# A change to a kernel

A Trainium2 kernel in raw Bass. Each change is traced through the code before it is run; then its result is given, and at the end why.

## The inputs

The reference program's inputs, by name, type and shape:

~~~text
L0_attn_x: float32 [1, 2048, 512]
L0_attn_w_qkv: float32 [1536, 512]
L0_attn_b_qkv: float32 [1536]
L0_attn_w_out: float32 [512, 512]
L0_attn_b_out: float32 [512]
L0_ffn_gate_W_packed: int32 [4096, 256]
L0_ffn_gate_scales: float32 [4096, 16]
L0_ffn_up_W_packed: int32 [4096, 256]
L0_ffn_up_scales: float32 [4096, 16]
L0_ffn_down_W_packed: int32 [512, 2048]
L0_ffn_down_scales: float32 [512, 128]
~~~

## The kernel

This version passes the check below. Parts that the changes do not touch are left out, as marked.

~~~python
from contextlib import ExitStack
import concourse.bass as bass
from concourse import mybir
ALU = mybir.AluOpType
ACT = mybir.ActivationFunctionType
AX = mybir.AxisListType
F32 = mybir.dt.float32
F32R = mybir.dt.float32r
F16 = mybir.dt.float16
BF16 = mybir.dt.bfloat16
I32 = mybir.dt.int32
P = 128
TOKENS = 2048
D = 512
KT = D // P
TB = 512
NTB = TOKENS // TB
# ... lines 18 to 21 left out
NPIECE = 3
GATE, UP, DOWN = 0, 1, 2
FP4_BLOCK = 32
SCALE_ROWS = 8
# ... lines 26 to 33 stand in the diff
GELU_A = 0.044715
GELU_C = 0.7978845608028654
FFN_BACK = CODE * CODE * CODE * 0.25
MASKED = -1e30
def f32(ap):
    return ap.bitcast(F32)
def cols(i, n):
    return slice(i * n, (i + 1) * n)
def split_products(pe, out, w_high, w_low, x_high, x_low, first, last):
    pe.matmul(out, w_high, x_high, start=first, stop=False, skip_group_check=True)
    pe.matmul(out, w_high, x_low, start=False, stop=False, skip_group_check=True)
    return pe.matmul(out, w_low, x_high, start=False, stop=last, skip_group_check=True)
QUARTERS = TB // P
def quarter(j):
    return slice(j * HD, (j + 1) * HD)
class NormConstants:
    def __init__(self, nc, ctx):
        self.averager = ctx.enter_context(nc.sbuf_tensor("averager", [P, HD], F32))
        self.eps = ctx.enter_context(nc.sbuf_tensor("eps", [P, 1], F32))
        self.spreaders = ctx.enter_context(nc.sbuf_tensor("spreaders", [P, QUARTERS, P], F32))
        self.mean = ctx.enter_context(nc.sbuf_tensor("mean", [P, P], F32))
        self.std = ctx.enter_context(nc.sbuf_tensor("std", [P, P], F32))
        self.ready = ctx.enter_context(nc.semaphore("constants_ready"))
    def fill(self, dve):
# ... lines 58 to 61 left out
        for j in range(QUARTERS):
            dve.memset(self.spreaders[j * HD:j * HD + 1, j, :], 1.0).then_inc(self.ready, 1)
    def wait(self, engine):
        engine.wait_ge(self.ready, 3 + QUARTERS)
class Norm:
    def __init__(self, nc, ctx, tag, x, x_high, x_low, centred, squares, constants, mean_bank, var_bank, x_loaded):
        def sem(name):
            return ctx.enter_context(nc.semaphore(f"{tag}_{name}"))
# ... lines 70 to 87 left out
    def quarter_sums(self, pe, bank, tile, k):
        for j in range(QUARTERS):
            last = pe.matmul(bank[quarter(j), 0:P], self.averager[:], tile[:, cols(j, P)],
                             start=(k == 0), stop=(k == KT - 1), skip_group_check=True)
        return last
    def spread(self, pe, bank, quarters):
        for j in range(QUARTERS):
            last = pe.matmul(bank[:, cols(j, P)], self.spreaders[:, j, :], quarters[:], start=True, stop=True,
                             skip_group_check=True)
        return last
    def sums(self, pe, tb):
# ... lines 99 to 102 left out
        for k in range(KT):
            last = self.quarter_sums(pe, self.mean_bank[tb % 2], self.x[:, k, cols(tb, TB)], k)
        last.then_inc(self.sums_ready, 1)
    def take_mean(self, act, tb):
# ... lines 107 to 109 left out
        act.activation(self.mean[:], self.mean_bank[tb % 2][:, 0:P], ACT.Copy).then_inc(self.mean_taken, 1)
    def spread_mean(self, pe, tb):
        pe.wait_ge(self.mean_taken, tb + 1)
        self.spread(pe, self.mean_bank[tb % 2], self.mean).then_inc(self.mean_ready, 1)
# ... lines 114 to 127 left out
    def variance(self, pe, tb):
        if tb >= 2:
            pe.wait_ge(self.normed_ready, KT * (tb - 1))
        for k in range(KT):
            pe.wait_ge(self.squares_ready, KT * tb + k + 1)
            last = self.quarter_sums(pe, self.var_bank[tb % 2], self.squares[:, k, :], k)
        last.then_inc(self.variance_ready, 1)
# ... lines 135 to 140 left out
    def invert(self, dve, tb):
        dve.wait_ge(self.std_ready, tb + 1)
        dve.reciprocal(self.std[:], self.std[:]).then_inc(self.rstd_ready, 1)
    def spread_inverse(self, pe, tb):
        pe.wait_ge(self.rstd_ready, tb + 1)
        self.spread(pe, self.var_bank[tb % 2], self.std).then_inc(self.spread_ready, 1)
    def scale(self, dve, tb):
        dve.wait_ge(self.spread_ready, tb + 1)
        for k in range(KT):
            tile = self.centred[tb % 2][:, k, :]
            dve.tensor_tensor(tile, tile, self.var_bank[tb % 2], ALU.mult).then_inc(self.normed_ready, 1)
# ... lines 152 to 156 left out
    def low(self, pool, tb):
        for k in range(KT):
            pool.wait_ge(self.high_ready, KT * tb + k + 1)
            pool.tensor_tensor(self.x_low[:, k, cols(tb, TB)], self.centred[tb % 2][:, k, :],
                               f32(self.x_high[:, k, cols(tb, TB)]), ALU.subtract).then_inc(self.low_ready, 1)
def ffn(nc, tag, x, bank, constants, packed, scales, x_in, x_out):
    with ExitStack() as ctx:
        def sb(name, shape, dtype):
            return ctx.enter_context(nc.sbuf_tensor(f"{tag}_{name}", shape, dtype))
        def sem(name):
            return ctx.enter_context(nc.semaphore(f"{tag}_{name}"))
# ... lines 168 to 173 left out
        with ExitStack() as overlaid:
            def norm_sb(name, shape):
                return overlaid.enter_context(nc.sbuf_tensor(f"{tag}_{name}", shape, F32))
# ... lines 177 to 209 left out
        block = ctx.enter_context(nc.Block())
        @block.sync
        def _(sp):
# ... lines 213 to 217 left out
            if x_in is not None:
                sp.dma_start(x[:, :, cols(0, TB)], x_in[:, :, cols(0, TB)]).then_inc(x_loaded[0], 16)
            for piece in range(NPIECE):
                load_words(0, piece)
            if x_in is not None:
                for tb in range(1, NTB):
                    sp.dma_start(x[:, :, cols(tb, TB)], x_in[:, :, cols(tb, TB)]).then_inc(x_loaded[tb], 16)
# ... lines 225 to 228 left out
            if x_out is not None:
                for tb in range(NTB):
                    for k in range(KT):
                        st = NTB * (NGROUP - 1) + tb
                        sp.wait_ge(down_free, KT * st + KT + k + 1)
                        sp.dma_start(x_out[:, k, cols(tb, TB)], x[:, k, cols(tb, TB)]).then_inc(stored, 16)
                sp.wait_ge(stored, 16 * NTB * KT)
        @block.tensor
        def _(pe):
            def gate_up_part(gg, s, tb, m, piece, first=False, norm=False):
# ... lines 239 to 243 left out
                for k in range(KT):
# ... lines 245 to 248 left out
                    last = split_products(
# ... lines 250 to 252 left out
                if piece == UP:
                    last.then_inc(gate_up_ready, 1)
# ... lines 255 to 260 left out
            def down(gg, s, tb):
# ... lines 262 to 264 left out
                for k in range(KT):
                    pe.wait_ge(down_free, 32 * gg + (16 * s + 4 * tb + k + 1))
                    for m in range(2):
                        last = split_products(
# ... lines 269 to 271 left out
                    last.then_inc(down_ready, 1)
# ... lines 273 to 321 left out
        def _(dve):
            def unpack(gg, s, piece, first=False):
# ... lines 324 to 342 left out
                dve.tensor_tensor(weight[:, q % 2, :, :], halves,
                                  word_scales[:, piece, :].unsqueeze(1).broadcast_to([P, 2, PIECE]),
                                  ALU.mult).then_inc(weight_ready, 1)
# ... lines 346 to 361 left out
            def add_down(gg, s, tb):
                for k in range(KT):
                    dve.wait_ge(down_ready, 32 * gg + (16 * s + 4 * tb + k + 1))
                    dve.scalar_tensor_tensor(out=x[:, k, cols(tb, TB)], in0=down_bank[k],
                                             scalar=FFN_BACK, in1=x[:, k, cols(tb, TB)],
                                             op0=ALU.mult, op1=ALU.add).then_inc(down_free, 1)
# ... lines 368 to 419 left out
        def _(act):
# ... lines 421 to 425 left out
            def gelu_tiles(gg, s, tb, tiles=range(2), after_down=None):
                for m in tiles:
# ... lines 428 to 436 left out
                    act.activation(inner[:, tb % 2, m, 0, :], product[m], ACT.Copy).then_inc(inner_high_ready, 1)
# ... lines 438 to 484 left out
        def _(pool):
# ... lines 486 to 519 left out
            gelu_tiles(0, 1, 0)
            group(0, 1, False)
            with pool.Fori(1, NGROUP // 2 - 1) as gg:
                group(gg, 0, False)
# ... lines 524 to 556 stand in the diff
         for item in [("chunk", t)] + ([("rows", ROWS_AT[t])] if t in ROWS_AT else [])]
# ... lines 558 to 563 stand in the diff
        return ITEMS_BEFORE.index(item)
    return len(ITEMS_BEFORE) + len(ITEMS) * during + ITEMS.index(item)
def item_at(place):
    if place < len(ITEMS_BEFORE):
# ... lines 568 to 572 left out
class Heads:
    STACK = 3 * HD
    ROWS = STACK + 2
    LOAD = 7 * 16
    def __init__(self, nc, ctx, max_bank, qk_parts, v_parts):
        def sb(name, shape, dtype):
            return ctx.enter_context(nc.sbuf_tensor(name, shape, dtype))
        def sem(name):
            return ctx.enter_context(nc.semaphore(name))
        self.queries, self.keys, self.values = [], [], []
        with ExitStack() as overlaid:
            self.norm_centred = overlaid.enter_context(nc.sbuf_tensor("qkv_centred", [P, 2, KT, TB], F32))
        self.add_slot(nc, ctx)
        self.max_bank, self.qk_parts, self.v_parts = max_bank, qk_parts, v_parts
# ... lines 587 to 592 stand in the diff
        self.key_mask = sb("key_mask", [P, P], F32)
        self.query_mask = sb("query_mask", [P, TB], F32)
        self.masked = sb("masked", [P, 2, TB], F32)
        self.token = sb("token", [P, len(DIAGONAL)], F32)
        self.key_mask_b = sb("key_mask_b", [P, P], BF16)
        with ExitStack() as overlaid:
            self.wv = overlaid.enter_context(nc.sbuf_tensor("wv", [P, KT, D], F32))
# ... lines 600 to 605 stand in the diff
        self.max_scores_ready = sem("max_scores_ready")
        self.max_taken = sem("max_taken")
        self.max_steps = sem("max_steps")
        self.max_parts_ready = sem("max_parts_ready")
        self.rows_in_bank = sem("rows_in_bank")
        self.rows_ready = sem("rows_ready")
    def add_slot(self, nc, ctx):
# ... lines 613 to 622 stand in the diff
                         self.qk_parts[part, bass.ds(h * HD, HD), :]).then_inc(self.loaded[i], 16)
# ... lines 624 to 630 stand in the diff
        if before < 0:
            return
        (kind, j), s = item_at(before)
        if kind == "chunk":
            pe.wait_ge(self.max_taken, 120 * hp + (SLOTS * s + j + 1))
        else:
            pe.wait_ge(self.rows_ready, 12 * hp + (NTB * s + RANK[j] + 1))
    def max_chunk(self, pe, hp, s, m):
# ... lines 639 to 643 left out
        width = TB if c < b else (qt % 4 + 1) * P
        out = self.max_bank[max_bank_of(s, ("chunk", m))]
        last = pe.matmul(out[:, 0:width], self.queries[i][0:self.STACK, cols(qt, P)],
                         self.keys[i][0:self.STACK, c * TB:c * TB + width], start=True, stop=True,
                         skip_group_check=True)
        last.then_inc(self.max_scores_ready, 1)
    def rows(self, pe, hp, s, b, alone=False):
        pe.wait_ge(self.max_parts_ready, 12 * hp + (4 * s + RANK[b] + 1))
        if not alone:
            self.wait_for_max_bank(pe, hp, s, ("rows", b))
        for j in range(4):
            last = pe.matmul(self.max_bank[max_bank_of(s, ("rows", b))][0:2, cols(j, P)],
                             self.max_parts[:, b % 2, j, :], self.ident_r[:],
                             start=True, stop=True, skip_group_check=True)
        last.then_inc(self.rows_in_bank, 1)
    def take_max(self, dve, hp, s, m):
        b, qt, c = CHUNKS[m]
        dve.wait_ge(self.max_scores_ready, 120 * hp + (SLOTS * s + m + 1))
        width = TB if c < b else (qt % 4 + 1) * P
# ... lines 663 to 666 left out
        else:
            d = DIAGONAL.index(m)
            if d >= 2:
                dve.wait_ge(self.max_taken, 120 * hp + (SLOTS * s + DIAGONAL[d - 2] + 1))
            elif s >= 1:
                dve.wait_ge(self.max_taken, 120 * hp + (SLOTS * (s - 1) + DIAGONAL[d - 2] + 1))
# ... lines 673 to 676 left out
    def split_max(self, dve, hp, s, b):
        n = 4 * s + RANK[b]
        dve.wait_ge(self.max_taken, 120 * hp + (SLOTS * s + LAST_CHUNK[b] + 1))
# ... lines 680 to 688 left out
    def store_rows(self, act, hp, s, b):
        act.wait_ge(self.rows_in_bank, 12 * hp + (4 * s + RANK[b] + 1))
        act.activation(self.queries[s % 3][self.STACK:self.ROWS, cols(b, TB)],
                       self.max_bank[max_bank_of(s, ("rows", b))][0:2, :], ACT.Copy).then_inc(self.rows_ready, 1)
FIRST_MAXIMA = 2 * NTB + 7
LEFT_TO_LAST = 3
def head_items_after(ep, s, tb):
    steps = 2 * KT * NTB - FIRST_MAXIMA
# ... lines 697 to 701 left out
def project_in(nc, x, bank, constants, w_v, b_v, w_qk, b_qk, qk_parts, v_parts, heads):
    with ExitStack() as ctx:
        def sb(name, shape, dtype):
            return ctx.enter_context(nc.sbuf_tensor(name, shape, dtype))
        def sem(name):
            return ctx.enter_context(nc.semaphore(name))
        ITEM_BANKS = 4
# ... lines 709 to 736 left out
        block = ctx.enter_context(nc.Block())
        @block.sync
        def _(sp):
# ... lines 740 to 756 left out
            for i in range(ITEM_BANKS):
                sp.wait_ge(stored[i], 16 * (TT + 2 * NTB) // ITEM_BANKS)
# ... lines 759 to 767 left out
            for s in range(ITEM_BANKS):
                sp.wait_ge(stored[s], 16 * (TT + NTILES * NTB) // ITEM_BANKS)
        @block.tensor
        def _(pe):
            def value_items(tts):
                for tt in tts:
# ... lines 774 to 776 left out
                    for k in range(KT):
# ... lines 778 to 783 left out
                        last = pe.matmul(bank[tt % ITEM_BANKS], x_high[:, k, cols(tt, P)], wv_low[:, k, :],
                                         start=False, stop=(k == KT - 1))
                    last.then_inc(item_ready, 1)
# ... lines 787 to 809 left out
            value_items(range(10, TT))
            for ep in range(NTILES // 2):
                for s in range(2):
                    pe.wait_ge(wt_low_ready, 2 * ep + (s + 1))
                    for tb in range(NTB):
                        pe.wait_ge(full_ready, 8 * ep + (TT + 4 * s + tb - ITEM_BANKS + 1))
                        for k in range(KT):
                            last = split_products(pe, bank[tb], wt_high[s][:, k, :], wt_low[s][:, k, :],
                                                  x_high[:, k, cols(tb, TB)], x_low[:, k, cols(tb, TB)],
                                                  k == 0, k == KT - 1)
                        last.then_inc(item_ready, 1)
# ... lines 821 to 827 stand in the diff
        @block.vector
        def _(dve):
            def value_items(tts):
                for tt in tts:
# ... lines 832 to 834 left out
                    dve.tensor_tensor(f32(parts[:, tt % ITEM_BANKS, 0, :]), bank[tt % ITEM_BANKS], v_bias[:],
                                      ALU.add)\
# ... lines 837 to 860 left out
            dve.tensor_copy(heads.ident_r[:], heads.ident[:]).then_inc(heads.constants_ready, 1)
            dve.tensor_copy(heads.ident_b[:], heads.ident[:]).then_inc(heads.constants_ready, 1)
            dve.tensor_copy(heads.key_mask_b[:], heads.key_mask[:]).then_inc(heads.constants_ready, 1)
# ... lines 864 to 879 left out
        def _(act):
            def tile_high(ep, s):
                act.wait_ge(item_ready, 8 * ep + (TT + 4 * (s - 1)))
                act.activation(wt_high[s][:], wt[:, bass.ds(2 * ep + s, 1), :, :].rearrange("p o k c -> p (o k) c"),
                               ACT.Copy).then_inc(wt_high_ready, 1)
            def pair(ep, last_pair):
# ... lines 886 to 900 left out
            act.activation(wv_high[:], wv[:], ACT.Copy).then_inc(wv_high_ready, 1)
# ... lines 902 to 914 left out
            act.activation(wt_high[0][:], wt[:, 0, :, :], ACT.Copy).then_inc(wt_high_ready, 1)
# ... lines 916 to 920 left out
        def _(pool):
# ... lines 922 to 927 left out
            def pair(ep, last_pair):
# ... lines 929 to 953 left out
            with pool.Fori(0, NTILES // 2 - 1) as ep:
                pair(ep, False)
            pair(NTILES // 2 - 1, True)
HPT = P // HD
EARLY_HEADS = range(0, HEADS - HPT)
# ... lines 959 to 977 stand in the diff
            return ctx.enter_context(nc.sbuf_tensor(name, shape, dtype))
        def sem(name):
            return ctx.enter_context(nc.semaphore(name))
        self.wo_high = sb("wo_high", [P, KT, D], F32R)
        with ExitStack() as overlaid:
            self.wo = overlaid.enter_context(nc.sbuf_tensor("wo", [P, KT, D], F32))
        self.wo_low = sb("wo_low", [P, KT, D], F32R)
        self.out_bias = sb("out_bias", [P, KT], F32)
        self.inverse_all = sb("inverse_all", [P, HEADS * TOKENS // P], F32)
        with ExitStack() as overlaid:
            self.from_heads = overlaid.enter_context(nc.sbuf_tensor("from_heads", [P, UNITS, TB], F32))
        self.normed_low = sb("normed_low", [P, UNITS, TB], F32R)
        self.normed_high = sb("normed_high", [P, UNITS, TB], F32R)
        self.inverse = sb("inverse", [P, UNITS, TB], F32)
        self.last_inverse = sb("last_inverse", [P, TB], F32)
# ... lines 993 to 999 left out
        self.unit_loaded = [sem(f"unit_loaded{i}") for i in range(UNITS)]
        self.scaled = sem("scaled")
        self.last_inverse_ready = sem("last_inverse_ready")
# ... lines 1003 to 1010 left out
    def rows(self, n):
        return P - HD if STEPS[n][1] == LATE_K else P
def load_from_heads(queue, o, o_heads, n):
    b, k = STEPS[n]
    queue.dma_start(o.from_heads[0:o.rows(n), n % UNITS, :], o_heads[k * P:k * P + o.rows(n), cols(b, TB)])\
         .then_inc(o.unit_loaded[n % UNITS], 16)
def load_inverse(queue, o, inverses, n):
    b, k = STEPS[n]
    heads = o.rows(n) // HD
    queue.dma_start(o.inverse[0:o.rows(n), n % UNITS, :],
                    inverses[k * HPT:k * HPT + heads, cols(b, TB)].unsqueeze(1).broadcast_to([heads, HD, TB]))\
         .then_inc(o.unit_loaded[n % UNITS], 16)
def move_sums(queue, o, dram, heads, to_chip, moved):
    tile, per_row = o.inverse_tile(heads)
    rows = dram[heads[0]:heads[-1] + 1].rearrange("h t -> (h t)").rearrange("(a t) -> a t", t=per_row)
    queue.dma_start(tile if to_chip else rows, rows if to_chip else tile).then_inc(moved, 16)
def attention(nc, x, bank, o_heads, sums, inverses, w_out, b_out, heads, o):
    with ExitStack() as ctx:
        def sb(name, shape, dtype):
            return ctx.enter_context(nc.sbuf_tensor(name, shape, dtype))
        def sem(name):
            return ctx.enter_context(nc.semaphore(name))
# ... lines 1033 to 1065 stand in the diff
            store(HEADS - 4, 0)
            heads.load(sp, HEADS - 1, 0)
            wait_for_stores(len(EARLY_HEADS))
            move_sums(sp, o, sums, EARLY_HEADS, True, o.sums_loaded)
            for n in range(UNITS):
                load_from_heads(sp, o, o_heads, n)
            store(HEADS - 4, 1)
# ... lines 1073 to 1075 left out
            for n in range(UNITS):
                load_inverse(sp, o, inverses, n)
            store(HEADS - 4, 2)
            wait_for_stores(LAST)
            move_sums(sp, o, sums, LATE_HEADS, True, o.sums_loaded)
# ... lines 1081 to 1083 left out
            for n in range(UNITS, len(STEPS)):
                sp.wait_ge(o.tile_done, KT * (n - UNITS + 1))
                load_from_heads(sp, o, o_heads, n)
                load_inverse(sp, o, inverses, n)
        @block.tensor
        def _(pe):
# ... lines 1090 to 1101 stand in the diff
                width = (b + 1) * TB - q0
                last = pe.matmul(score_bank_of(s, u)[:, 0:width], keys[i][0:ROWS, cols(kt, P)],
                                 queries[i][0:ROWS, q0:q0 + width], start=True, stop=(kt < 4 * b),
                                 skip_group_check=True)
                if kt < 4 * b:
                    last.then_inc(scores_ready, 1)
            def masks(s, u):
# ... lines 1109 to 1130 stand in the diff
                    of, u = divmod(t + AHEAD, SLOTS)
                    scores(hp, s + of, u)
                    masks_of(s + of, u, False)
                    heads.max_chunk(pe, hp, s + 1, t)
                    if t in ROWS_AT:
# ... lines 1136 to 1143 stand in the diff
                first = g == 0 and n == 0 or g > 0 and n == LAST_OF_GROUP[g - 1] + 1
                pe.wait_ge(o.scaled_low, n + 1)
                if n == 0:
                    pe.wait_ge(o.wo_low_ready, 1)
                    pe.wait_ge(heads.max_taken, SLOTS * HEADS)
                    pe.wait_ge(heads.rows_ready, NTB * HEADS)
                for f in range(KT):
                    if first and g >= 1 and g != 6:
                        pe.wait_ge(o.x_updated, KT * (5 if g == 7 else g - 1) + f + 1)
                    split_products(pe, bank[f if g == 6 else 4 + f], o.wo_high[:, k, cols(f, P)],
                                   o.wo_low[:, k, cols(f, P)], o.normed_high[:, n % UNITS, :],
                                   o.normed_low[:, n % UNITS, :], first, n == LAST_OF_GROUP[g])\
                        .then_inc(o.tile_done, 1)
            def last_head(hp):
                for t in range(SLOTS):
                    u = t + AHEAD
                    if u < SLOTS:
                        scores(hp, 0, u)
                        masks_of(0, u, False)
                    if t in ROWS_AT and ROWS_AT[t] in OWN_ROWS:
                        heads.rows(pe, hp, 0, ROWS_AT[t], alone=True)
                    if u < SLOTS:
                        masks_of(0, u, True)
# ... lines 1167 to 1180 stand in the diff
            last_head(HEADS // 3)
        @block.vector
        def _(dve):
            def head(hp, s):
                for m in range(SLOTS):
                    heads.take_max(dve, hp, s + 1, m)
                    if m == LAST_CHUNK[CHUNKS[m][0]]:
                        heads.split_max(dve, hp, s + 1, CHUNKS[m][0])
            heads.fill_ones(dve, 2)
            def scale(n):
# ... lines 1191 to 1207 stand in the diff
                if g == 0:
                    dve.wait_ge(o.bias_loaded, 16)
                for f in range(KT):
                    dve.wait_ge(o.tile_done, KT * n + f + 1)
                    tile = x[:, f, cols(b, TB)]
                    product = bank[f if g == 6 else 4 + f]
                    if k == LATE_K:
                        dve.tensor_tensor(tile, product, tile, ALU.add).then_inc(o.x_updated, 1)
                    else:
                        dve.scalar_tensor_tensor(out=tile, in0=product, scalar=o.out_bias[:, f:f + 1], in1=tile,
                                                 op0=ALU.add, op1=ALU.add).then_inc(o.x_updated, 1)
            def invert(hs, moved):
# ... lines 1220 to 1226 stand in the diff
            head(HEADS // 3 - 1, 1)
            invert(EARLY_HEADS, 1)
            head(HEADS // 3 - 1, 2)
            for n in range(6):
                scale(n)
            invert(LATE_HEADS, 2)
            scale(6)
            scale(7)
# ... lines 1235 to 1246 stand in the diff
            scale(14)
            scale(15)
            update(4)
            last_head_out(1)
            last_head_out(0)
            update(5)
            update(6)
# ... lines 1254 to 1275 stand in the diff
                    exps(hp, s + of, u)
                    if t in ROWS_AT:
                        heads.store_rows(act, hp, s + (ROWS_AT[t] not in OWN_ROWS), ROWS_AT[t])
                    if t % BATCH == BATCH - 1:
                        take_outs(hp, s, t)
            def high(n):
                act.wait_ge(o.scaled, scaled_at(n))
                act.activation(o.normed_high[:, n % UNITS, :], o.from_heads[:, n % UNITS, :], ACT.Copy)\
                   .then_inc(o.scaled_high, 1)
# ... lines 1285 to 1301 stand in the diff
            act.wait_ge(o.wo_loaded, 16)
            act.activation(o.wo_high[:], o.wo[:], ACT.Copy).then_inc(o.wo_high_ready, 1)
# ... lines 1304 to 1312 stand in the diff
                pool.wait_ge(o.scaled_high, n + 1)
                pool.tensor_tensor(o.normed_low[:, n % UNITS, :], o.from_heads[:, n % UNITS, :],
                                   f32(o.normed_high[:, n % UNITS, :]), ALU.subtract).then_inc(o.scaled_low, 1)
def attend(nc, x, bank, constants, w_v, b_v, w_qk, b_qk, w_out, b_out, qk_parts, v_parts, o_heads, sums, inverses):
    with ExitStack() as ctx:
        heads = Heads(nc, ctx, bank[4:8], qk_parts, v_parts)
        project_in(nc, x, bank, constants, w_v, b_v, w_qk, b_qk, qk_parts, v_parts, heads)
        o = OutProjection(nc, ctx)
        attention(nc, x, bank, o_heads, sums, inverses, w_out, b_out, heads, o)
def build(nc, x_in, packed, scales, w_v, b_v, w_qk, b_qk, w_out, b_out, out):
    def scratch(name, shape):
        return nc.dram_tensor(name, shape, F32, kind="Internal").ap()
    qk_parts = scratch("qk_parts", (2, 2 * D, TOKENS))
    v_parts = scratch("v_parts", (HEADS, P, TT, HD))
    o_heads = scratch("o_heads", (D, TOKENS))
    sums = scratch("sums", (HEADS, TOKENS))
    inverses = scratch("inverses", (HEADS, TOKENS))
    with ExitStack() as ctx:
        x = ctx.enter_context(nc.sbuf_tensor("x", [P, KT, TOKENS], F32))
        psum = ctx.enter_context(nc.psum_tensor("psum", [P, 8, TB], F32))
        bank = [psum[:, i, :] for i in range(8)]
        constants = NormConstants(nc, ctx)
        ffn(nc, "ffn1", x, bank, constants, packed, scales, x_in, None)
        attend(nc, x, bank, constants, w_v, b_v, w_qk, b_qk, w_out, b_out, qk_parts, v_parts, o_heads, sums, inverses)
# ... lines 1337 to 1385 left out
~~~

## The check

Each version is built for the chip and then run in the instruction-level simulator with its race detector on. The run must end, and the outputs must be finite and agree with the reference within bounds. A version can fail by a data race, a semaphore race, a deadlock, NaN or inf, wrong values, a read of memory that it has not written, or a refusal by the build. The simulator fills memory that was never written with NaN and refuses most reads of bytes that still belong to an earlier tile.

## Change 1, to the kernel above

~~~diff
--- before.py
+++ after.py
@@ -26,8 +26,6 @@
 HEADS = 16
 HD = D // HEADS
 TT = TOKENS // P
-VCOLS = HD + 1
-LANE = 64
 SM_SCALE = 1.0 / float(HD) ** 0.5
 EPS = 1e-5
 CODE = 2.0 ** 14
@@ -524,33 +522,22 @@
                 group(gg, 1, False)
             group(NGROUP // 2 - 1, 0, False)
             group(NGROUP // 2 - 1, 1, True)
-def tiles_of_block(b):
-    diagonal = [4 * b + 3 - j for j in range(4)]
-    if b < 2:
-        return list(range(4 * b + 4))
-    spread = [kt for j in range(4) for kt in (2 * j, 2 * j + 1, diagonal[j])]
-    return spread + list(range(8, 4 * b))
-LANES = [[(b, kt) for b in lane for kt in tiles_of_block(b)] for lane in ((3, 0), (2, 1))]
-TILES = [tile for pair in zip(*LANES) for tile in pair]
 BLOCKS = (3, 2, 1, 0)
+TILES = [(b, kt) for b in BLOCKS for kt in range(4 * b + 4)]
 RANK = {b: BLOCKS.index(b) for b in BLOCKS}
 CHUNKS = [(b, qt, c) for b in BLOCKS for qt in range(4 * b, 4 * b + 4) for c in range(b + 1)]
 SLOTS = len(TILES)
 FIRST_OF_BLOCK = [[tile[0] for tile in TILES].index(b) for b in BLOCKS]
-LAST_OF_BLOCK = [max(t for t in range(SLOTS) if TILES[t][0] == b) for b in BLOCKS]
 LAST_CHUNK = {b: max(m for m in range(SLOTS) if CHUNKS[m][0] == b) for b in BLOCKS}
-LANE_OF = {b: lane for lane in range(2) for b, _ in LANES[lane]}
-OUTS = [(2,), (3,), (1, 0)]
-OUT_DONE = [max(t for t in range(SLOTS) if TILES[t][0] in blocks) for blocks in OUTS]
-OUTS_BEFORE = {3: 0, 2: 0, 1: 1, 0: 2}
+OUT_DONE = [max(t for t in range(SLOTS) if TILES[t][0] == b) for b in BLOCKS]
+NOUT = len(BLOCKS)
 SCORE_BANKS = 3
 BATCH = 4
 AHEAD = BATCH
-RING = 2 * BATCH
+RING = 3 * BATCH
 DIAGONAL_TILES = [t for t in range(SLOTS) if TILES[t][1] >= 4 * TILES[t][0]]
-ORDER = [t for j in range(0, SLOTS, BATCH)
-         for t in sorted(range(j, j + BATCH), key=lambda t: (t in DIAGONAL_TILES, t not in DIAGONAL_TILES and t % 2, t))]
-FIRST_SCORE = [u for u in range(SLOTS) if TILES[ORDER[u]][0] not in [TILES[t][0] for t in ORDER[:u]]]
+BATCHES = SLOTS // BATCH
+QUADS = [i for i in range(BATCHES) if BATCH * i not in DIAGONAL_TILES]
 ROWS_AT = {3: 0, 19: 3, 31: 2, 39: 1}
 OWN_ROWS = (0,)
 ITEMS = [item for t in range(SLOTS)
@@ -558,6 +545,18 @@
 ITEMS_BEFORE = [item for item in ITEMS if item[0] == "chunk" or item[1] not in OWN_ROWS]
 MAX_BANKS = 4
 DIAGONAL = [m for m in range(SLOTS) if CHUNKS[m][2] == CHUNKS[m][0]]
+def rows_of_values(q):
+    return quarter(QUARTERS - 1 - q)
+def rows_of_sums(q, last_head):
+    return rows_of_values(q) if last_head else quarter(q)
+def diagonal_rounds():
+    for r in range(BATCH + 1):
+        for lane in range(QUARTERS):
+            q = QUARTERS - 1 - lane
+            if r <= q:
+                yield "values", q, r
+            else:
+                yield "sums", lane, r - q - 1
 def place_of(s, item):
     during = s if item[0] == "rows" and item[1] in OWN_ROWS else s - 1
     if during < 0:
@@ -587,6 +586,7 @@
         self.chunk_max = sb("chunk_max", [P, 2, 4, NTB], F32)
         self.minus_max = sb("minus_max", [P, 2, 4], F32)
         self.max_parts = sb("max_parts", [P, 2, 4, 2], F32R)
+        self.ones = sb("ones", [P, HD], F32)
         self.ident = sb("ident", [P, P], F32)
         self.ident_r = sb("ident_r", [P, P], F32R)
         self.ident_b = sb("ident_b", [P, P], BF16)
@@ -600,6 +600,7 @@
             self.wv_high = overlaid.enter_context(nc.sbuf_tensor("wv_high", [P, KT, D], F32R))
             self.wv_low = overlaid.enter_context(nc.sbuf_tensor("wv_low", [P, KT, D], F32R))
         self.add_slot(nc, ctx)
+        self.left_free = sb("left_free", [P, TB], F32)
         self.filled = sem("filled")
         self.constants_ready = sem("heads_constants_ready")
         self.loaded = [sem(f"head_loaded{i}") for i in range(3)]
@@ -613,10 +614,11 @@
         i = len(self.queries)
         self.queries.append(ctx.enter_context(nc.sbuf_tensor(f"queries{i}", [self.ROWS, TOKENS], F32R)))
         self.keys.append(ctx.enter_context(nc.sbuf_tensor(f"keys{i}", [self.ROWS, TOKENS], F32R)))
-        self.values.append(ctx.enter_context(nc.sbuf_tensor(f"values{i}", [P, TT, LANE], F32)))
+        self.values.append(ctx.enter_context(nc.sbuf_tensor(f"values{i}", [P, TT, HD], F32)))
     def fill_ones(self, engine, i):
         engine.memset(f32(self.keys[i][self.STACK:self.ROWS, :]), 1.0).then_inc(self.constants_ready, 1)
-        engine.memset(self.values[i][:, :, HD:LANE], 1.0).then_inc(self.constants_ready, 1)
+        if i == 0:
+            engine.memset(self.ones[:], 1.0).then_inc(self.constants_ready, 1)
     def load(self, sp, h, i):
         for part, row in ((0, 0), (1, HD), (0, 2 * HD)):
             sp.dma_start(f32(self.queries[i][row:row + HD, :]),
@@ -624,7 +626,7 @@
         for part, row in ((0, 0), (0, HD), (1, 2 * HD)):
             sp.dma_start(f32(self.keys[i][row:row + HD, :]),
                          self.qk_parts[part, bass.ds(h * HD + D, HD), :]).then_inc(self.loaded[i], 16)
-        sp.dma_start(self.values[i][:, :, 0:HD],
+        sp.dma_start(self.values[i][:],
                      self.v_parts[bass.ds(h, 1)].rearrange("o p t c -> (o p) t c")).then_inc(self.loaded[i], 16)
     def wait_for_max_bank(self, pe, hp, s, item):
         before = place_of(s, item) - MAX_BANKS
@@ -821,7 +823,7 @@
                         for kind, j in head_items_after(ep, s, tb):
                             if kind == "chunk":
                                 if j == 0:
-                                    pe.wait_ge(heads.constants_ready, 7)
+                                    pe.wait_ge(heads.constants_ready, 6)
                                 heads.max_chunk(pe, 0, 0, j)
                             else:
                                 heads.rows(pe, 0, 0, j)
@@ -959,19 +961,19 @@
 LATE_HEADS = range(HEADS - HPT, HEADS - 1)
 LAST = HEADS - 1
 LATE_K = KT - 1
-STEPS = [(b, k) for b in (2, 3, 1) for k in range(LATE_K)] + [(2, LATE_K), (3, LATE_K)]
+STEPS = [(b, k) for b in (3, 2, 1) for k in range(LATE_K)] + [(3, LATE_K), (2, LATE_K)]
 STEPS += [(0, k) for k in range(LATE_K)] + [(1, LATE_K), (0, LATE_K)]
 STEPS_AT = {1: [0], 2: [1], 3: [2], 4: [3], 5: [4], 6: [5], 7: [6, 7], 8: [8, 9], 9: [10]}
 BEHIND = range(11, len(STEPS))
 UNITS = 8
 LAST_OF_GROUP = [2, 5, 8, 9, 10, 13, 14, 15]
-LAST_HEAD_OUT = (2, 3, 1, 0)
-SCALED = [0, 1, 2, 3, 4, 5, 6, 7, 8, 9, "block 2", 10, 11, 12, "block 3", 13, 14, 15, "block 1", "block 0"]
+LAST_HEAD_OUT = (3, 2, 1, 0)
+SCALED = [0, 1, 2, 3, 4, 5, 6, 7, 8, 9, "block 3", 10, 11, 12, "block 2", 13, 14, 15, "block 1", "block 0"]
 def group_of(n):
     return min(g for g in range(len(LAST_OF_GROUP)) if n <= LAST_OF_GROUP[g])
 def scaled_at(n):
     b, k = STEPS[n]
-    return SCALED.index(f"block {b}" if k == LATE_K else n) + 1
+    return QUARTERS * (SCALED.index(f"block {b}" if k == LATE_K else n) + 1)
 class OutProjection:
     def __init__(self, nc, ctx):
         def sb(name, shape, dtype):
@@ -1033,33 +1035,36 @@
         heads.add_slot(nc, ctx)
         ROWS, queries, keys, values = heads.ROWS, heads.queries, heads.keys, heads.values
         probs = sb("probs", [P, RING, TB], F32)
-        heads_out = sb("heads_out", [P, 2, TB], F32)
-        start = sb("start", [P, 4], F32)
+        heads_out = sb("heads_out", [P, NOUT, 2, P], F32)
+        quads = sb("quads", [P, 2, TB], F32)
+        start = sb("start", [P, 7], F32)
         score_bank, out_bank = bank[0:SCORE_BANKS], bank[SCORE_BANKS]
         scores_ready = sem("scores_ready")
         probs_ready = sem("probs_ready")
         out_ready = sem("out_ready")
         out_free = sem("out_free")
-        out_stored = [sem(f"out_stored{e}") for e in range(len(OUTS))]
+        out_stored = [sem(f"out_stored{e}") for e in range(NOUT)]
+        quad_steps = sem("quad_steps")
+        quads_met = sem("quads_met")
         block = ctx.enter_context(nc.Block())
         @block.sync
         def _(sp):
-            def store(h0, s, outs=range(len(OUTS))):
-                for e in outs:
-                    sp.wait_ge(out_free, 3 * h0 + (3 * s + e + 1 + 3))
-                    for b in OUTS[e]:
-                        row = LANE_OF[b] * LANE
-                        sp.dma_start(o_heads[bass.ds(h0 * HD + s * HD, HD), cols(b, TB)],
-                                     heads_out[row:row + HD, e // 2, :]).then_inc(out_stored[e], 16)
-                        sp.dma_start(sums[bass.ds(h0 + s, 1), cols(b, TB)],
-                                     heads_out[row + HD:row + VCOLS, e // 2, :]).then_inc(out_stored[e], 16)
+            def store(h0, s):
+                for e in range(NOUT):
+                    b = BLOCKS[e]
+                    sp.wait_ge(out_free, NOUT * h0 + (NOUT * s + e + 1 + 1))
+                    for q in range(QUARTERS):
+                        sp.dma_start(o_heads[bass.ds(h0 * HD + s * HD, HD), b * TB + q * P:b * TB + (q + 1) * P],
+                                     heads_out[rows_of_values(q), e, 0, :]).then_inc(out_stored[e], 16)
+                    sp.dma_start(sums[bass.ds(h0 + s, 1), cols(b, TB)].rearrange("o (q t) -> (o q) t", q=QUARTERS),
+                                 heads_out[0:P:HD, e, 1, :]).then_inc(out_stored[e], 16)
             def wait_for_stores(heads_stored):
-                for e in range(len(OUTS)):
-                    sp.wait_ge(out_stored[e], 32 * len(OUTS[e]) * (heads_stored + 1))
+                for e in range(NOUT):
+                    sp.wait_ge(out_stored[e], 80 * (heads_stored + 1))
             heads.load(sp, 2, 2)
             sp.dma_start(o.wo[:], w_out).then_inc(o.wo_loaded, 16)
             sp.dma_start(o.out_bias[:], b_out).then_inc(o.bias_loaded, 16)
-            with sp.Fori(0, HEADS // 3 - 1) as hp:
+            for hp in range(HEADS // 3 - 1):
                 for s in range(3):
                     store(3 * hp, s)
                     heads.load(sp, 3 * hp + (s + 3), s)
@@ -1090,12 +1095,12 @@
             def score_bank_of(s, u):
                 return score_bank[(SLOTS * s + u) % SCORE_BANKS]
             def scores(hp, s, u, first=False):
-                b, kt = TILES[ORDER[u]]
+                b, kt = TILES[u]
                 i = s % 3
-                if u in FIRST_SCORE:
+                if u in FIRST_OF_BLOCK:
                     pe.wait_ge(heads.rows_ready, 12 * hp + (4 * s + RANK[b] + 1))
                     if s == 2 and u == 0:
-                        pe.wait_ge(heads.constants_ready, 9)
+                        pe.wait_ge(heads.constants_ready, 7)
                 if not (first and u < SCORE_BANKS):
                     pe.wait_ge(probs_ready, 120 * hp + (SLOTS * s + u - SCORE_BANKS + 1))
                 q0 = max(b * TB, kt * P)
@@ -1109,22 +1114,48 @@
                 for v in (u - 1, u):
                     pe.matmul(score_bank_of(s, v)[:, 0:P], heads.ident_b[:], heads.key_mask_b[:],
                               start=False, stop=True, skip_group_check=True).then_inc(scores_ready, 1)
-            def with_values(hp, s, t, columns=VCOLS):
+            def value_lane(s, t, q):
                 b, kt = TILES[t]
-                i = s % 3
-                if t in FIRST_OF_BLOCK:
-                    pe.wait_ge(out_free, 9 * hp + (3 * s + OUTS_BEFORE[b] + 3))
-                if t % BATCH == 0:
-                    pe.wait_ge(probs_ready, 120 * hp + (SLOTS * s + t + BATCH))
-                off = max(0, kt * P - b * TB)
-                row = t % 2 * LANE
-                last = pe.matmul(out_bank[row:row + columns, off:TB], values[i][:, kt, 0:columns],
-                                 probs[:, (SLOTS * s + t) % RING, 0:TB - off], start=(t in FIRST_OF_BLOCK),
-                                 stop=(t in LAST_OF_BLOCK), skip_group_check=True)
-                if t in OUT_DONE:
+                col = (q - max(0, kt - 4 * b)) * P
+                return pe.matmul(out_bank[rows_of_values(q), 0:P], values[s % 3][:, kt, :],
+                                 probs[:, (SLOTS * s + t) % RING, col:col + P], start=(t in FIRST_OF_BLOCK),
+                                 stop=(t in OUT_DONE), skip_group_check=True)
+            def sum_lane(tile, q, j, last_head=False):
+                col = (q - j) * P
+                return pe.matmul(out_bank[rows_of_sums(q, last_head), P:2 * P], heads.ones[:],
+                                 tile[:, col:col + P], start=False, stop=False, skip_group_check=True)
+            def meet_quad(hp, s, i):
+                c = QUADS.index(i)
+                pe.wait_ge(quad_steps, 54 * hp + 18 * (s + 1) + 3 * (c + 1))
+                for q in range(QUARTERS):
+                    last = sum_lane(quads[:, c % 2, :], q, 0)
+                last.then_inc(quads_met, 1)
+            def meet_batch(hp, s, i, last_head=False):
+                t0 = BATCH * i
+                tiles = [probs[:, (SLOTS * s + t0 + j) % RING, :] for j in range(BATCH)]
+                if t0 in FIRST_OF_BLOCK:
+                    pe.wait_ge(out_free, 3 * NOUT * hp + (NOUT * s + FIRST_OF_BLOCK.index(t0) + 1))
+                pe.wait_ge(probs_ready, 120 * hp + (SLOTS * s + t0 + BATCH))
+                diagonal = t0 in DIAGONAL_TILES
+                if diagonal and not last_head:
+                    for n, (kind, q, j) in enumerate(diagonal_rounds()):
+                        if n == BATCH * QUARTERS and i - 1 in QUADS:
+                            meet_quad(hp, s, i - 1)
+                        last = value_lane(s, t0 + j, q) if kind == "values" else sum_lane(tiles[j], q, j)
+                else:
+                    for j in range(BATCH):
+                        for q in range(j if diagonal else 0, QUARTERS):
+                            last = value_lane(s, t0 + j, q)
+                    if last_head:
+                        for j in range(BATCH):
+                            for q in range(j if diagonal else 0, QUARTERS):
+                                last = sum_lane(tiles[j], q, j if diagonal else 0, last_head)
+                if i - 1 in QUADS and not diagonal and not last_head:
+                    meet_quad(hp, s, i - 1)
+                if t0 + BATCH - 1 in OUT_DONE:
                     last.then_inc(out_ready, 1)
             def masks_of(s, u, in_batch):
-                if ORDER[u] in DIAGONAL_TILES and ORDER[u] % 2 == 1 and (u % BATCH == BATCH - 1) == in_batch:
+                if u in DIAGONAL_TILES and u % 2 == 1 and (u % BATCH == BATCH - 1) == in_batch:
                     masks(s, u)
             def head(hp, s):
                 for t in range(SLOTS):
@@ -1136,8 +1167,7 @@
                         heads.rows(pe, hp, s + (ROWS_AT[t] not in OWN_ROWS), ROWS_AT[t])
                     masks_of(s + of, u, True)
                     if t % BATCH == BATCH - 1:
-                        for v in range(t + 1 - BATCH, t + 1):
-                            with_values(hp, s, v)
+                        meet_batch(hp, s, t // BATCH)
             def project(n):
                 k = STEPS[n][1]
                 g = group_of(n)
@@ -1167,14 +1197,11 @@
                     if t % BATCH == BATCH - 1:
                         for n in STEPS_AT.get(t // BATCH, []):
                             project(n)
-                        for v in range(t + 1 - BATCH, t + 1):
-                            with_values(hp, 0, v, columns=LANE)
+                        meet_batch(hp, 0, t // BATCH, last_head=True)
                 for n in BEHIND:
                     project(n)
             for u in range(AHEAD):
                 scores(0, 0, u, first=True)
-                if ORDER[u] in DIAGONAL_TILES and ORDER[u] % 2 == 1:
-                    masks(0, u)
             with pe.Fori(0, HEADS // 3) as hp:
                 for s in range(3):
                     head(hp, s)
@@ -1191,17 +1218,17 @@
                 unit = n % UNITS
                 dve.wait_ge(o.unit_loaded[unit], 32 * (n // UNITS + 1))
                 tile = o.from_heads[0:o.rows(n), unit, :]
-                dve.tensor_tensor(tile, tile, o.inverse[0:o.rows(n), unit, :], ALU.mult).then_inc(o.scaled, 1)
+                dve.tensor_tensor(tile, tile, o.inverse[0:o.rows(n), unit, :], ALU.mult).then_inc(o.scaled, QUARTERS)
             def last_head_out(b):
-                e = [b in blocks for blocks in OUTS].index(True)
+                e = RANK[b]
                 n = STEPS.index((b, LATE_K))
-                row = LANE_OF[b] * LANE
-                dve.wait_ge(out_free, 3 * LAST + e + 1 + 3)
-                dve.reciprocal(o.last_inverse[row:row + HD, :], heads_out[row + HD:row + LANE, e // 2, :])\
-                   .then_inc(o.last_inverse_ready, 1)
+                dve.wait_ge(out_free, NOUT * LAST + e + 1 + 1)
+                dve.reciprocal(o.last_inverse[:, cols(e, P)], heads_out[:, e, 1, :]).then_inc(o.last_inverse_ready, 1)
                 dve.wait_ge(o.last_inverse_ready, LAST_HEAD_OUT.index(b) + 1)
-                dve.tensor_tensor(o.from_heads[P - HD:P, n % UNITS, :], heads_out[row:row + HD, e // 2, :],
-                                  o.last_inverse[row:row + HD, :], ALU.mult).then_inc(o.scaled, 1)
+                for q in range(QUARTERS):
+                    dve.tensor_tensor(o.from_heads[P - HD:P, n % UNITS, cols(q, P)],
+                                      heads_out[rows_of_values(q), e, 0, :],
+                                      o.last_inverse[rows_of_values(q), cols(e, P)], ALU.mult).then_inc(o.scaled, 1)
             def update(g):
                 n = LAST_OF_GROUP[g]
                 b, k = STEPS[n]
@@ -1220,7 +1247,7 @@
                 tile, _ = o.inverse_tile(hs)
                 dve.wait_ge(o.sums_loaded, 16 * moved)
                 dve.reciprocal(tile, tile).then_inc(o.inverse_ready, 1)
-            with dve.Fori(0, HEADS // 3 - 1) as hp:
+            for hp in range(HEADS // 3 - 1):
                 for s in range(3):
                     head(hp, s)
             head(HEADS // 3 - 1, 0)
@@ -1235,12 +1262,12 @@
             update(0)
             scale(8)
             scale(9)
-            last_head_out(2)
+            last_head_out(3)
             update(1)
             scale(10)
             scale(11)
             scale(12)
-            last_head_out(3)
+            last_head_out(2)
             scale(13)
             update(2)
             update(3)
@@ -1254,22 +1281,23 @@
             update(7)
         @block.scalar
         def _(act):
-            def exps(hp, s, u):
-                t = ORDER[u]
-                b, kt = TILES[t]
+            def exps(hp, s, u, summed=True):
+                b, kt = TILES[u]
                 width = TB - max(0, kt * P - b * TB)
+                i = u // BATCH - RING // BATCH
+                if u % BATCH == 0 and summed and i % BATCHES in QUADS:
+                    act.wait_ge(quad_steps, 54 * hp + 18 * (s + i // BATCHES + 1) + 3 * (QUADS.index(i % BATCHES) + 1))
                 act.wait_ge(scores_ready, 120 * hp + (SLOTS * s + u + 1))
-                act.activation(probs[:, (SLOTS * s + t) % RING, 0:width], score_bank[(SLOTS * s + u) % SCORE_BANKS][:, 0:width],
+                act.activation(probs[:, (SLOTS * s + u) % RING, 0:width],
+                               score_bank[(SLOTS * s + u) % SCORE_BANKS][:, 0:width],
                                ACT.Exp, scale=SM_SCALE).then_inc(probs_ready, 1)
-            def take_out(hp, s, e, columns=VCOLS):
-                act.wait_ge(out_ready, 9 * hp + (3 * s + e + 1))
-                act.wait_ge(out_stored[e], 96 * len(OUTS[e]) * hp + 32 * len(OUTS[e]) * (s + 1))
-                rows = slice(min(LANE_OF[b] for b in OUTS[e]) * LANE, max(LANE_OF[b] for b in OUTS[e]) * LANE + columns)
-                act.activation(heads_out[rows, e // 2, :], out_bank[rows, :], ACT.Copy).then_inc(out_free, 1)
-            def take_outs(hp, s, t, columns=VCOLS):
-                for e in range(len(OUTS)):
-                    if t - BATCH < OUT_DONE[e] <= t:
-                        take_out(hp, s, e, columns)
+            def take_out(hp, s, e):
+                act.wait_ge(out_ready, 3 * NOUT * hp + (NOUT * s + e + 1))
+                act.wait_ge(out_stored[e], 240 * hp + 80 * (s + 1))
+                act.activation(heads_out[:, e, :, :], out_bank[:, 0:2 * P], ACT.Copy).then_inc(out_free, 1)
+            def take_outs(hp, s, t):
+                if t in OUT_DONE:
+                    take_out(hp, s, OUT_DONE.index(t))
             def head(hp, s):
                 for t in range(SLOTS):
                     of, u = divmod(t + AHEAD, SLOTS)
@@ -1285,17 +1313,17 @@
             def last_head(hp):
                 for t in range(SLOTS):
                     if t + AHEAD < SLOTS:
-                        exps(hp, 0, t + AHEAD)
+                        exps(hp, 0, t + AHEAD, summed=False)
                     if t in ROWS_AT and ROWS_AT[t] in OWN_ROWS:
                         heads.store_rows(act, hp, 0, ROWS_AT[t])
                     if t % BATCH == BATCH - 1:
                         for n in STEPS_AT.get(t // BATCH + 1, BEHIND[:3]):
                             high(n)
-                        take_outs(hp, 0, t, columns=LANE)
+                        take_outs(hp, 0, t)
                 for n in BEHIND[3:]:
                     high(n)
             for u in range(AHEAD):
-                exps(0, 0, u)
+                exps(0, 0, u, summed=False)
             with act.Fori(0, HEADS // 3) as hp:
                 for s in range(3):
                     head(hp, s)
@@ -1304,9 +1332,27 @@
             last_head(HEADS // 3)
         @block.gpsimd
         def _(pool):
-            pool.memset(start[:, 0:1], 0.0).then_inc(out_free, 3)
-            for e in range(len(OUTS)):
-                pool.memset(start[:, e + 1:e + 2], 0.0).then_inc(out_stored[e], 32 * len(OUTS[e]))
+            def add_quad(hp, s, i):
+                c = QUADS.index(i)
+                total = quads[:, c % 2, :]
+                steps = 54 * hp + 18 * (s + 1) + 3 * c
+                tiles = [probs[:, (SLOTS * s + BATCH * i + j) % RING, :] for j in range(BATCH)]
+                pool.wait_ge(quads_met, 18 * hp + (6 * s + c + 1))
+                pool.wait_ge(probs_ready, 120 * hp + (SLOTS * s + BATCH * i + 2))
+                pool.tensor_tensor(total, tiles[0], tiles[1], ALU.add).then_inc(quad_steps, 1)
+                for j in (2, 3):
+                    pool.wait_ge(quad_steps, steps + j - 1)
+                    pool.wait_ge(probs_ready, 120 * hp + (SLOTS * s + BATCH * i + j + 1))
+                    pool.tensor_tensor(total, total, tiles[j], ALU.add).then_inc(quad_steps, 1)
+            pool.memset(start[:, 0:1], 0.0).then_inc(out_free, 1)
+            for e in range(NOUT):
+                pool.memset(start[:, e + 1:e + 2], 0.0).then_inc(out_stored[e], 80)
+            pool.memset(start[:, 5:6], 0.0).then_inc(quad_steps, 18)
+            pool.memset(start[:, 6:7], 0.0).then_inc(quads_met, 2)
+            for hp in range(HEADS // 3):
+                for s in range(3):
+                    for i in QUADS:
+                        add_quad(hp, s, i)
             pool.wait_ge(o.wo_high_ready, 1)
             pool.tensor_tensor(o.wo_low[:], o.wo[:], f32(o.wo_high[:]), ALU.subtract).then_inc(o.wo_low_ready, 1)
             for n in range(len(STEPS)):
~~~

### Trace

1. Hunks in order.
- `VCOLS`, `LANE` go. `TILES` is block-major: block 3 is t 0-15, block 2 16-27, block 1 28-35, block 0 36-39. `OUT_DONE` = [15,27,35,39], `NOUT` 4, `RING` 12, `QUADS` = [0,1,2,4,5,7].
- New row helpers and `diagonal_rounds`.
- New `ones` [P,32], `left_free`; `values` shrinks to HD columns; `constants_ready` waits become 6 and 7.
- `STEPS`, `SCALED` swap blocks 2 and 3; `scaled` counts in fours.
- `heads_out` [P,4,2,P], `quads`, semaphores `quad_steps`, `quads_met`; `store` issues 5 DMAs per block; the SP and DVE loops become Python loops.
- PE: `value_lane`, `sum_lane`, `meet_quad`, `meet_batch` on `out_bank` (bank 3).
- DVE `last_head_out`; ACT `exps` gains a wait, `take_out` copies 256 columns.
- Pool: `add_quad` and seeds.

2. `constants_ready`. Each `fill_ones` gave 2 increments and now gives 1, with 2 for slot 0. The old 7 held slots 0 and 1 (4) plus three copies; the new count is 2+1+3 = 6, and slot 2 makes 7. Both waits match, provided the slot 0 and 1 calls are as inferred; those calls are left out. `ones` is covered by the wait for 6 on PE.

3. `out_free`, `out_ready`, `out_stored`. Seed 1, then one increment per `take_out`. PE at head H, block e waits `4H+e+1`, which is all earlier copies. `store` waits `4H+e+2`, the copy of that block. Five DMAs give 80; `take_out` waits 80(H+1), the seed plus H stores. Stores of head H cannot issue before that copy, so the count is met by one set of increments only. `last_head_out` waits 60+e+2, the copy for head 15.

4. `quad_steps`. Seed 18, 3 per quad, 6 quads per head: 18 per head, 54 per `hp`. Before quad c of head H the value is 18(H+1)+3c = `steps`. For j=2 the wait is `steps+1`, for j=3 `steps+2`. `meet_quad` waits `steps+3`. Head 0, c=0: 21. Head 14, c=5: 270+18 = 288, the final total 18+270.

5. `quads_met`. Seed 2, one increment per meet. For global quad g = 6H+c Pool waits g+1. The buffer `quads[:, c % 2]` was last read by meet g-2, after which the value is 2+(g-1) = g+1. Since 6 is even, c%2 alternates across heads. Each quad batch i is met in batch i+1: 0 in 1, 1 in 2, 2 in diagonal 3, 4 in 5, 5 in 6, 7 in 8. `diagonal_rounds` yields 5×4 = 20 items, so n == 16 is reached, and every quad is met once.

6. `probs` ring against Pool. Global tile 40H+u, slot modulo 12 (120 per `hp` divides by 12). `exps` for batch B overwrites batch B-3. With u=12, i=0: wait 18(s+1)+3, quad 0 done. With u=0, i=-3, `i % 10` = 7, `i // 10` = -1: wait 18s+18, the last quad of head s-1; for head 0 this is skipped. The waits at `u % BATCH == 0` stand before the other three activations in ACT's queue. In the last head `summed=False` starts at u=4, i=-2, batch 8, a diagonal batch that Pool never reads; u 0-3 of head 15 come from `head()` with the wait in place.

7. `probs` ring against PE. The exp of tile T waits `scores_ready` T+1. Score T is issued at step T-4, after the `meet_batch` of tile T-12, issued by step T-9. The Trainium skill, TensorE: Matmul & The Clock Gate, states that matmuls start and end in program order, so those reads are finished.

8. Deadlock? `meet_quad(i-1)` at step 4i+3 needs exps up to 4i-1 and meet g-2, both earlier. ACT's wait for quad B-3 needs exps of batch B-3 and an earlier meet. `meet_batch` at step t0+3 needs exps to t0+3, which ACT issues at its step t0-1, ahead of its `take_out` at that step; PE's `out_free` wait then follows that copy, whose `out_ready` came from the previous batch. No cycle forms.

9. PSUM bits in bank 3. `sum_lane` always has `start=False`. Does it add onto the previous block's sums? The Trainium skill, PSUM — Partial Sum Buffer, states that a first matmul clears the bits of the whole bank on the quadrants it writes, and a later one overwrites where bits are clear. Each `value_lane` at the block's first tile clears its own quadrant. Blocks 3, 2, 1: all four starts precede any sum, as batches 0, 4, 7 have i-1 outside `QUADS`. Block 0 begins diagonal, t0=36: round 0 is values for q=3,2,1,0 at j=0, all with start; the first sum comes in round 1 (lane 3, r=1>0). Last head: values come before sums. The warning about two open groups does not apply, since each quadrant gets one start per block.

10. Coverage. Values q runs r=0..q; sums of lane L run j = r-(3-L)-1 = 0..L. Column (q-j)·128 stays within width 512-128j, so no unwritten `probs` column is read. `stop` is true only for q=3 at j=3; the same page says the last flag has no effect on the chip, and each call carries `skip_group_check=True`. All 128 partitions × 256 columns are written before `take_out`. In meet order `last` is the final matmul of the diagonal batch.

11. Masks. Diagonal tiles are now four consecutive u; odd u triggers `masks` for the pair (u-1, u). u%4=1 goes in the first call, u%4=3 in the second, at the same step as its score. Banks (40s+u)%3 differ within a pair. Tiles 0-3 are not diagonal, so the removed prologue mask is not needed there.

12. Layout. Values of quarter q sit at rows `quarter(3-q)` and `store` reads them there. Sums sit at `quarter(q)`, replicated over 32 rows; `heads_out[0:P:HD, e, 1, :]` takes partitions 0, 32, 64, 96 in dim 0 against `(o q) t`, a [4,128] pair. In the last head the sums lie on the value rows, so `last_head_out` has both SBUF inputs starting on one partition, 32 wide, output at 96. `last_inverse` uses distinct columns per e. `take_out` copies a [P,256] source to a contiguous [P,2,128] destination, equal in element count.

13. `scaled`. `scale` adds 4 at once, `last_head_out` 4×1, all from DVE. `SCALED` follows the DVE order: 8, 9, block 3, 10-12, block 2, 13. Step 9 is (3, LATE_K), wait 4×11 = 44. Block 3's copy occurs at ACT step 15; `high(9)` at batch 7. Block 2's copy at step 27 precedes `high(10)` at batch 8. Blocks 1 and 0 need `high(14)`, `high(15)`, after the loop. `scale(9)` needs `tile_done` of step 1, long past.

14. Space per partition. `values` drop 3×2048 = 6144 B; `ones` +128, `left_free` +2048, `probs` +8192, `quads` +4096, `heads_out` 4096 unchanged. Net +8320 B, plus 12 for `start`. The total is not formed here.

15. Weighing. No certain fault appears. The counts of all new semaphores close exactly. The riskiest new access is ACT overwriting a `probs` slot that Pool reads, closed by `act.wait_ge(quad_steps, ...)`; next is the start-less `sum_lane`, closed by `start=(t in FIRST_OF_BLOCK)`. Open risks are SBUF growth and the stepped-partition DMA. The version is expected to pass.

Verdict before the run: it passes the check (chance of passing: 66 in 100).

### Result

The version passed the check. It also gave the right result on a Trainium2 chip.

## Why change 1 passed

A near version failed with a data race:

~~~text
PsumBankConflict: PSUM bank conflict (core 0): Activation READ(psum) and the earlier PE WRITE(psum) both use PSUM bank 3, partitions 0-31, and nothing orders them: the earlier instruction is PE instruction #10684 and engine Activation is only synchronized with PE instructions through #10668.
Prior Instruction I-8538 :  PE Matmult out=[dt.float32@psum_set+1792:[[4096, 32], [1, 128]]] in=[dt.float32@probs_set+384:[[6144, 128], [1, 128]], dt.float32@values0_set:[[512, 128], [1, 32]]] start_tensor_calc=True stop_tensor_calc=False tile_size=(128, 32) tile_position=(0, 0) 
[cut]
~~~

From that version to this one (the hunks that bear on the fault; 4 others are left out):

~~~diff
--- before.py
+++ after.py
@@ -558,6 +558,4 @@
             else:
                 yield "sums", lane, r - q - 1
-def out_columns(b):
-    return cols(RANK[b] % 2, 2 * P)
 def place_of(s, item):
     during = s if item[0] == "rows" and item[1] in OWN_ROWS else s - 1
@@ -1120,10 +1118,10 @@
                 b, kt = TILES[t]
                 col = (q - max(0, kt - 4 * b)) * P
-                return pe.matmul(out_bank[rows_of_values(q), out_columns(b)][:, 0:P], values[s % 3][:, kt, :],
+                return pe.matmul(out_bank[rows_of_values(q), 0:P], values[s % 3][:, kt, :],
                                  probs[:, (SLOTS * s + t) % RING, col:col + P], start=(t in FIRST_OF_BLOCK),
                                  stop=(t in OUT_DONE), skip_group_check=True)
-            def sum_lane(b, tile, q, j, last_head=False):
+            def sum_lane(tile, q, j, last_head=False):
                 col = (q - j) * P
-                return pe.matmul(out_bank[rows_of_sums(q, last_head), out_columns(b)][:, P:2 * P], heads.ones[:],
+                return pe.matmul(out_bank[rows_of_sums(q, last_head), P:2 * P], heads.ones[:],
                                  tile[:, col:col + P], start=False, stop=False, skip_group_check=True)
             def meet_quad(hp, s, i):
@@ -1131,12 +1129,11 @@
                 pe.wait_ge(quad_steps, 54 * hp + 18 * (s + 1) + 3 * (c + 1))
                 for q in range(QUARTERS):
-                    last = sum_lane(TILES[BATCH * i][0], quads[:, c % 2, :], q, 0)
+                    last = sum_lane(quads[:, c % 2, :], q, 0)
                 last.then_inc(quads_met, 1)
             def meet_batch(hp, s, i, last_head=False):
                 t0 = BATCH * i
-                b = TILES[t0][0]
                 tiles = [probs[:, (SLOTS * s + t0 + j) % RING, :] for j in range(BATCH)]
                 if t0 in FIRST_OF_BLOCK:
-                    pe.wait_ge(out_free, 3 * NOUT * hp + (NOUT * s + RANK[b] + 1))
+                    pe.wait_ge(out_free, 3 * NOUT * hp + (NOUT * s + FIRST_OF_BLOCK.index(t0) + 1))
                 pe.wait_ge(probs_ready, 120 * hp + (SLOTS * s + t0 + BATCH))
                 diagonal = t0 in DIAGONAL_TILES
@@ -1298,5 +1295,5 @@
                 act.wait_ge(out_ready, 3 * NOUT * hp + (NOUT * s + e + 1))
                 act.wait_ge(out_stored[e], 240 * hp + 80 * (s + 1))
-                act.activation(heads_out[:, e, :, :], out_bank[:, out_columns(BLOCKS[e])], ACT.Copy).then_inc(out_free, 1)
+                act.activation(heads_out[:, e, :, :], out_bank[:, 0:2 * P], ACT.Copy).then_inc(out_free, 1)
             def take_outs(hp, s, t):
                 if t in OUT_DONE:
@@ -1348,5 +1345,5 @@
                     pool.wait_ge(probs_ready, 120 * hp + (SLOTS * s + BATCH * i + j + 1))
                     pool.tensor_tensor(total, total, tiles[j], ALU.add).then_inc(quad_steps, 1)
-            pool.memset(start[:, 0:1], 0.0).then_inc(out_free, 2)
+            pool.memset(start[:, 0:1], 0.0).then_inc(out_free, 1)
             for e in range(NOUT):
                 pool.memset(start[:, e + 1:e + 2], 0.0).then_inc(out_stored[e], 80)
~~~

The place most open to failure is `out_bank`, PSUM bank 3: PE starts the next block's `value_lane` matmuls in it while ACT's `take_out` may still be copying the last block. The rule, from the Trainium skill, PSUM — Partial Sum Buffer: two engines must not use one bank and quadrant at once, even on disjoint columns.

The line that keeps it is `pe.wait_ge(out_free, 3 * NOUT * hp + (NOUT * s + FIRST_OF_BLOCK.index(t0) + 1))`, together with the seed `.then_inc(out_free, 1)`. For head H and block e the wait is 4H+e+1: the seed plus all 4H+e earlier copies.

The near version seeded `out_free` with 2 under the same wait value and alternated column halves through `out_columns(b)`. The wait was then met with one copy outstanding: block 0 of head H waits for 4H+4, which the seed gives together with 4H+2 copies, without the copy of block 1. The message shows this: I-8538 reads `probs` and `values0`, has `start_tensor_calc=True` and writes 32 partitions of bank 3, a `value_lane` of a block's first tile. The output offset 1792 is 3×512+256, the second column half; `probs_set+384` is ring slot 0 with q=3, and `values0_set` has no offset, so s=0 and kt=0. By the printed `TILES` this is t=36, the start of block 0. It points to the last head: in `head` the score issued at step 39 first waits on `probs_ready` for an exp that ACT issues after the copy of block 1, and `last_head` issues no such score. The Activation read is cut from the message, but `take_out` is the only Activation read of bank 3 in the printed `attention`, here the copy of block 1; ACT was ordered only through #10668, the write being #10684. The halves differ, the bank does not. A chip could raise the collision error if the two accesses overlapped in time (not run).

The trace in hindsight. Step 3 decided it: with seed 1, the wait `4H+e+1` covers "all earlier copies", so the next block's `value_lane` and `sum_lane` matmuls never write bank 3 during a `take_out`.

Step 15 ranked the `probs` ring and `sum_lane` as riskiest and did not name this bank handover, where the near version failed. Step 2 rested on left-out `fill_ones` calls. The result settles both open doubts: the SBUF growth fits, and the `heads_out[0:P:HD, e, 1, :]` DMA builds and gave right values on the chip.

To carry over. When a change reseeds a semaphore that hands a PSUM bank between PE and ACT, recount seed plus increments at the first reuse and confirm that every earlier copy out of that bank is covered. Two column halves of one bank and quadrant do not make a double buffer.
